# Rescheduling projection, output matmuls and gate-input delivery inside the GRU scan steps

A Trainium2 kernel in raw Bass, reviewed for correctness before it was run.

## The reference

~~~python
import numpy as np
import jax
import jax.numpy as jnp
def _softmax(x, axis=-1):
    return jax.nn.softmax(x, axis=axis)
def _gelu(x):
    return jax.nn.gelu(x, approximate=True)
def _silu(x):
    return jax.nn.silu(x)
def _sigmoid(x):
    return jax.nn.sigmoid(x)
def _layernorm(x, axis=-1, eps=1e-05):
    m = jnp.mean(x, axis=axis, keepdims=True)
    v = jnp.var(x, axis=axis, keepdims=True)
    return (x - m) / jnp.sqrt(v + eps)
def _scatter_add(tgt, idx, src, axis=0):
    return tgt.at[idx].add(src)
def _segment_sum(src, seg, n):
    return jax.ops.segment_sum(src, seg, n)
kernel_name = 'mk_cond_resid_d2_seqx_r4_f08289'
def setup_inputs(seed: int=0):
    np.random.seed(seed)
    _w = jnp.asarray
    def _rec_inputs():
        import jax
        import jax.numpy as jnp
        _rk = jax.random.key(seed)
        x = -0.0002928 + 1 * jax.random.normal(jax.random.fold_in(_rk, 1), (8, 512, 256), jnp.float32)
        _lenS = 512 - jax.random.randint(jax.random.fold_in(_rk, 7), (8,), 0, max(1, 512 // 4) + 1, jnp.int32)
        _lenS2 = 512 - jax.random.randint(jax.random.fold_in(_rk, 8), (8,), 0, max(1, 512 // 4) + 1, jnp.int32)
        cond_1024 = 0.0061147 + 1.02565 * jax.random.normal(jax.random.fold_in(_rk, 11), (8, 256), jnp.float32)
        return (x, cond_1024)
    x, cond_1024 = _rec_inputs()
    def _L0_cond_setup():
        import jax, jax.numpy as jnp
        import numpy as np
        D, HS, HE, E, K = (256, 512, 256, 8, 2)
        B, T = (4, 256)
        N_SHARED = 1
        key = jax.random.key(seed)
        ks = jax.random.split(key, 9)
        g = lambda k, shape, s: jax.random.normal(k, shape, jnp.float32) * s
        return {'x': g(ks[0], (B, T, D), 1.0), 't_emb': g(ks[1], (B, D), 1.0), 'router_W': g(ks[2], (2 * D, E), 0.01), 'router_bias': jnp.zeros((E,), jnp.float32), 'w1': g(ks[3], (D, HS), 0.02), 'w3': g(ks[4], (D, HS), 0.02), 'w2': g(ks[5], (HS, D), 0.02), 'W1e': g(ks[6], (E, D, HE), 0.02), 'W2e': g(ks[7], (E, HE, D), 0.02)}
    _L0_cond_all = _L0_cond_setup()
    _L0_cond_in = {k: v for k, v in _L0_cond_all.items() if k in ('router_W', 'router_bias', 'w1', 'w3', 'w2', 'W1e', 'W2e')}
    del _L0_cond_all
    def _L1_cond_setup():
        import jax, jax.numpy as jnp
        import numpy as np
        B, T, C = (64, 128, 256)
        key = jax.random.key(seed)
        ks = jax.random.split(key, 17)
        s_in = 1.0 / np.sqrt(C)
        def lin(kw, kb, fan_in):
            s = 1.0 / np.sqrt(fan_in)
            W = jax.random.uniform(kw, (C, fan_in), jnp.float32, -s, s)
            b = jax.random.uniform(kb, (C,), jnp.float32, -s, s)
            return (W, b)
        Wxz, bxz = lin(ks[0], ks[1], C)
        Whz, bhz = lin(ks[2], ks[3], C)
        Wxr, bxr = lin(ks[4], ks[5], C)
        Whr, bhr = lin(ks[6], ks[7], C)
        Wxh, bxh = lin(ks[8], ks[9], C)
        Whh, bhh = lin(ks[10], ks[11], C)
        Whq, bhq = lin(ks[12], ks[13], C)
        X = jax.random.normal(ks[14], (B, T, C), jnp.float32)
        h0 = jax.random.normal(ks[15], (B, C), jnp.float32)
        return {'X': X, 'h0': h0, 'Wxz': Wxz, 'bxz': bxz, 'Whz': Whz, 'bhz': bhz, 'Wxr': Wxr, 'bxr': bxr, 'Whr': Whr, 'bhr': bhr, 'Wxh': Wxh, 'bxh': bxh, 'Whh': Whh, 'bhh': bhh, 'Whq': Whq, 'bhq': bhq}
    _L1_cond_all = _L1_cond_setup()
    _L1_cond_in = {k: v for k, v in _L1_cond_all.items() if k in ('Wxz', 'bxz', 'Whz', 'bhz', 'Wxr', 'bxr', 'Whr', 'bhr', 'Wxh', 'bxh', 'Whh', 'bhh', 'Whq', 'bhq')}
    del _L1_cond_all
    return {'x': x, 'cond_1024': cond_1024, 'L0_cond_router_W': _L0_cond_in['router_W'], 'L0_cond_router_bias': _L0_cond_in['router_bias'], 'L0_cond_w1': _L0_cond_in['w1'], 'L0_cond_w3': _L0_cond_in['w3'], 'L0_cond_w2': _L0_cond_in['w2'], 'L0_cond_W1e': _L0_cond_in['W1e'], 'L0_cond_W2e': _L0_cond_in['W2e'], 'L1_cond_Wxz': _L1_cond_in['Wxz'], 'L1_cond_bxz': _L1_cond_in['bxz'], 'L1_cond_Whz': _L1_cond_in['Whz'], 'L1_cond_bhz': _L1_cond_in['bhz'], 'L1_cond_Wxr': _L1_cond_in['Wxr'], 'L1_cond_bxr': _L1_cond_in['bxr'], 'L1_cond_Whr': _L1_cond_in['Whr'], 'L1_cond_bhr': _L1_cond_in['bhr'], 'L1_cond_Wxh': _L1_cond_in['Wxh'], 'L1_cond_bxh': _L1_cond_in['bxh'], 'L1_cond_Whh': _L1_cond_in['Whh'], 'L1_cond_bhh': _L1_cond_in['bhh'], 'L1_cond_Whq': _L1_cond_in['Whq'], 'L1_cond_bhq': _L1_cond_in['bhq']}
def reference(x, cond_1024, L0_cond_router_W, L0_cond_router_bias, L0_cond_w1, L0_cond_w3, L0_cond_w2, L0_cond_W1e, L0_cond_W2e, L1_cond_Wxz, L1_cond_bxz, L1_cond_Whz, L1_cond_bhz, L1_cond_Wxr, L1_cond_bxr, L1_cond_Whr, L1_cond_bhr, L1_cond_Wxh, L1_cond_bxh, L1_cond_Whh, L1_cond_bhh, L1_cond_Whq, L1_cond_bhq):
    import jax
    import jax.numpy as jnp
    def _L0_cond_ref(x, t_emb, router_W, router_bias, w1, w3, w2, W1e, W2e):
        import jax, jax.numpy as jnp
        import numpy as np
        D, HS, HE, E, K = (256, 512, 256, 8, 2)
        B, T = (4, 256)
        N_SHARED = 1
        Bb, Tt, C = x.shape
        xf = x.reshape(-1, C)
        tf = jnp.broadcast_to(t_emb[:, None, :], (Bb, Tt, C)).reshape(-1, C)
        N = xf.shape[0]
        shared = jax.nn.silu(xf @ w1) * (xf @ w3) @ w2
        s = jax.nn.sigmoid((jnp.concatenate([xf, tf], axis=-1) @ router_W).astype(jnp.float32))
        sel_scores = s + router_bias
        _, topk_idx = jax.lax.top_k(sel_scores, K)
        s_sel = jnp.take_along_axis(s, topk_idx, axis=1)
        denom = s_sel.sum(axis=1, keepdims=True)
        gates = jnp.where(denom > 1e-09, s_sel / (denom + 1e-09), 1.0 / K).astype(x.dtype)
        combine = jnp.zeros((N, E), x.dtype).at[jnp.arange(N)[:, None], topk_idx].add(gates)
        h = jax.nn.gelu(jnp.einsum('nc,ech->enh', xf, W1e), approximate=False)
        y = jnp.einsum('enh,ehc->enc', h, W2e)
        routed = jnp.einsum('ne,enc->nc', combine, y)
        return ((shared + routed) / (N_SHARED + K)).reshape(Bb, Tt, C)
    def _L1_cond_ref(X, h0, Wxz, bxz, Whz, bhz, Wxr, bxr, Whr, bhr, Wxh, bxh, Whh, bhh, Whq, bhq):
        import jax, jax.numpy as jnp
        import numpy as np
        B, T, C = (64, 128, 256)
        Xz = jnp.einsum('btc,hc->tbh', X, Wxz) + bxz
        Xr = jnp.einsum('btc,hc->tbh', X, Wxr) + bxr
        Xh = jnp.einsum('btc,hc->tbh', X, Wxh) + bxh
        def step(H, xs):
            xz, xr, xh = xs
            Z = jax.nn.sigmoid(xz + H @ Whz.T + bhz)
            R = jax.nn.sigmoid(xr + H @ Whr.T + bhr)
            H_tilda = jnp.tanh(xh + R * H @ Whh.T + bhh)
            H_new = Z * H + (1.0 - Z) * H_tilda
            Y = H_new @ Whq.T + bhq
            return (H_new, Y)
        _, Ys = jax.lax.scan(step, h0, (Xz, Xr, Xh))
        return jnp.transpose(Ys, (1, 0, 2))
    x = x + _L0_cond_ref(x, cond_1024, L0_cond_router_W, L0_cond_router_bias, L0_cond_w1, L0_cond_w3, L0_cond_w2, L0_cond_W1e, L0_cond_W2e)
    x = x + _L1_cond_ref(x, cond_1024, L1_cond_Wxz, L1_cond_bxz, L1_cond_Whz, L1_cond_bhz, L1_cond_Wxr, L1_cond_bxr, L1_cond_Whr, L1_cond_bhr, L1_cond_Wxh, L1_cond_bxh, L1_cond_Whh, L1_cond_bhh, L1_cond_Whq, L1_cond_bhq)
    return x
_drawn_inputs = setup_inputs
def setup_inputs(seed=0):
    import zlib
    import numpy as np
    out = dict(_drawn_inputs(seed))
    spreads = {'L0_cond_router_bias': (0.0, 0.554)}
    factors = {'cond_1024': 2.983,
     'L0_cond_router_W': 8.0,
     'L0_cond_w1': 7.149,
     'L0_cond_w3': 7.03,
     'L0_cond_w2': 7.05,
     'L0_cond_W1e': 4.449,
     'L0_cond_W2e': 4.341,
     'L1_cond_bxz': 47.982,
     'L1_cond_Whz': 4.074,
     'L1_cond_bhz': 52.178,
     'L1_cond_Wxr': 40.356,
     'L1_cond_bxr': 64.0,
     'L1_cond_Whr': 64.0,
     'L1_cond_bhr': 64.0,
     'L1_cond_bxh': 20.631,
     'L1_cond_bhh': 21.956,
     'L1_cond_Whh': 3.397,
     'L1_cond_bhq': 5.762}
    for name, (base, spread) in spreads.items():
        noise = np.random.default_rng([zlib.crc32(name.encode()), seed]).standard_normal(out[name].shape)
        drawn = base * np.exp(spread * noise) if base else spread * noise
        out[name] = jnp.asarray(drawn.astype(out[name].dtype))
    for name, factor in factors.items():
        out[name] = (out[name] * factor).astype(out[name].dtype)
    return out
~~~

## The kernel before

This version passed the check below.

Parts that the change does not touch are left out, as marked.

~~~python
import concourse.bass as bass
from concourse import mybir
from contextlib import ExitStack
def moe_then_gru(nc, x, cond, router_w, router_b, w1, w3, w2, we1, we2,
                 wxz, bxz, whz, bhz, wxr, bxr, whr, bhr, wxh, bxh, whh, bhh, whq, bhq, out):
    F32 = mybir.dt.float32
    F32R = mybir.dt.float32r
    ALU = mybir.AluOpType
    ACT = mybir.ActivationFunctionType
    AX = mybir.AxisListType
    B, T, C = x.shape
    P = 128
    TS = P // B
    NT = T // TS
    KC = C // P
    HS = w1.shape[1]
    NE = we1.shape[0]
    HE = we1.shape[2]
    NSH = HS // P
    NUP = NSH + NE
    NDN = 1 + NE
    NG = 4
    GW = C // NG
    Q = 32
    NI = GW // Q
    GATES = 3
    RW = GATES * GW
    PAIR = 2 * P
    XRING = NT // 2
    FEW = 2
    TOP_K = 2
    SHARE = 1.0 / (1 + TOP_K)
    HALF = TS // 2
    AHEAD = 3
    ctx = ExitStack()
    with ctx:
        def sb(name, shape, dtype=F32):
            return ctx.enter_context(nc.sbuf_tensor(name, shape, dtype))
        def sem(name):
            return ctx.enter_context(nc.semaphore(name))
# ... lines 41 to 109 left out
        r_bank = ctx.enter_context(nc.psum_tensor("r_bank", [P, 512], F32))
        zc_bank = ctx.enter_context(nc.psum_tensor("zc_bank", [P, 512], F32))
        up_ps = [ctx.enter_context(nc.psum_tensor(f"up_ps{i}", [P, 512], F32)) for i in range(2)]
        dn_ps = [ctx.enter_context(nc.psum_tensor(f"dn_ps{i}", [P, 512], F32)) for i in range(2)]
        misc = ctx.enter_context(nc.psum_tensor("misc", [P, 512], F32))
        aux = ctx.enter_context(nc.psum_tensor("aux", [P, 512], F32))
        r_ps, z_ps, c_ps = r_bank[:, 0:GW], zc_bank[:, 0:GW], zc_bank[:, GW:2 * GW]
        tr_ps = [r_bank, zc_bank]
        by_group = nc.dram_tensor("gate_inputs_by_group", [NG, P, RW], F32, kind="Internal").ap()
# ... lines 119 to 156 left out
        xp_stored = [sem(f"xp_stored{q}") for q in range(2)]
        xs_first = sem("xs_first")
        xs_second = sem("xs_second")
        xs_step = [sem(f"xs_step{s}") for s in range(AHEAD)]
        bits_set = sem("bits_set")
        xs_zeroed = sem("xs_zeroed")
        seeded_r = sem("seeded_r")
        seeded_zc = sem("seeded_zc")
# ... lines 165 to 189 left out
        EARLY = 4
        WEIGHTS = [(0, "x", 0), (2, "x", 1), (4, "x", 2), (1, "h", 0), (3, "h", 1), (5, "h", 2), (6, "q", 0)]
        WSCALE = {"x": [1.0, 1.0, 1.0], "h": [1.0, 1.0, 0.5], "q": [1.0]}
        HEAD_TR = [("x", 0), ("x", 1), ("cond", 0)]
        ROUND_TR = [[], [], [("w", 0), ("w", 1)], [("w", 2)], [("w", 3), ("w", 4)], [("w", 5), ("w", 6)], [], []]
        GROUPS = HEAD_TR + sum(ROUND_TR, [])
        NTR = len(GROUPS)
        WEIGHTS_DONE = GROUPS.index(("w", len(WEIGHTS) - 1)) + 1
# ... lines 198 to 200 left out
        LDR, LDX, LDH = 16 * 3, 16 * 3, 16 * 4
        LDB = 16 * (2 * GATES + 1)
        COLS = [slice(i * GW, (i + 1) * GW) for i in range(GATES)]
        def w13_cols(half):
            return slice(half * HS // 2, (half + 1) * HS // 2)
        def in_round(e):
            sizes = [len(HEAD_TR)] + [len(r) for r in ROUND_TR]
            return range(sum(sizes[:e + 1]), sum(sizes[:e + 2]))
        def evacuate(m):
# ... lines 210 to 213 left out
            if kind == "cond":
                return condT[:, :, :].rearrange("p k t -> p (k t)"), src[:, 0:C], 1.0
            _, part, gate = WEIGHTS[i]
            s = WSCALE[part][gate]
            if part == "x":
                return wxT[:, :, :, COLS[gate]], src[:, 0:KC * C].rearrange("p (k j n) -> p k j n", k=KC, j=NG), s
            if part == "h":
                return whT[:, gate, :, :].rearrange("p k c -> p (k c)"), src[:, 0:KC * C], s
            return wqT[:, :, :].rearrange("p k c -> p (k c)"), src[:, 0:KC * C], s
        def sig(p):
            return first_sig if p == 0 else later_sig
        UNITS = [~0, ~1, ~2, ~3] + list(range(NE))
        NGR = 1 + NE
        UP_MM = 2 * KC * 3
        SPAN = 2 * TS
        FIRST_STEP = 7
        FIRST_R = SPAN - FIRST_STEP - TS
        NPAIR = NT // 2
        PIECES = 2
        PCOLS = GATES * C // PIECES
        PROJ1 = {2: (-2, 0, 0), 3: (-2, 0, 1), 4: (-2, 1, 0), 5: (-2, 1, 1), 18: (-1, 0, 0), 19: (-1, 0, 1), 20: (-1, 1, 0), 21: (-1, 1, 1)}
        X1_2 = {1: -2, 17: -1}
        OUT2 = {2: -4, 18: -3}
        LAST_DOWN2 = {0: -2, 16: -1}
        UP_ORDER = [SPAN - 1] + [r for r in range(SPAN - 1) if r not in OUT2 and r not in LAST_DOWN2]
        SHARED_UP = {3: 4, 6: 7, 8: 9, 10: 11, 12: 13, 24: 25, 26: 27, 28: 29}
        BOTH, EVEN_TILE, ODD_TILE = (0, 2), (0, 1), (1, 2)
        UP_GAP2, begin = {}, 0
        for r in UP_ORDER:
            end = begin + (3 if r in X1_2 else 5)
            UP_GAP2[r] = [(m, BOTH) for m in range(begin, end)]
            begin = end
            if r in SHARED_UP:
                halved = begin
                UP_GAP2[r].append((halved, EVEN_TILE))
                begin += 1
            elif r in SHARED_UP.values():
                UP_GAP2[r].append((halved, ODD_TILE))
        assert begin == len(UNITS) * UP_MM
        def chunks_of(g):
            return NSH if g == 0 else HE // P
        def in_slots(kind, i, tile, count):
            return [(kind, i, tile, part, 0, 2) for part in range(count)]
        FIRST_HALVES = [(0, k, h) for k in range(chunks_of(0)) for h in range(2)]
        NEXT_HALVES = [(g, k, h) for g in range(1, NGR - 1) for k in range(chunks_of(g)) for h in range(2)]
        DOWNS1 = {r: [] for r in range(SPAN)}
        GAP2 = {r: [] for r in range(SPAN)}
        def place_downs(r, tile, halves):
            for g, k in dict.fromkeys(half[:2] for half in halves):
                taken = [half[2] for half in halves if half[:2] == (g, k)]
                DOWNS1[r].append(("down", g, tile, k, taken[0], taken[-1] + 1))
        for base, here in ((22, 0), (6, -1)):
            for i in range(10):
                place_downs(base + i, here, NEXT_HALVES[3 * i:3 * i + 3])
        for early, here, later in ((15, 0, 0), (SPAN - 1, -1, 1)):
            place_downs(early, later, FIRST_HALVES[0:2])
            for i in range(2):
                place_downs((early + 1 + i) % SPAN, here, FIRST_HALVES[3 * i + 2:3 * i + 5])
        for r, tile in OUT2.items():
            GAP2[r] = in_slots("out", 0, tile, NI)
        for r, tile in LAST_DOWN2.items():
            GAP2[r] = in_slots("down", NE, tile, HE // P)
        ADD2 = {0: [(8, -2)], 1: [(0, -1)], 7: [(1, -1)], 8: [(2, -1)], 9: [(3, -1)], 11: [(4, -1)], 12: [(5, -1)], 13: [(6, -1)], 15: [(7, -1)],
                16: [(8, -1)], 17: [(0, 0)], 23: [(1, 0)], 24: [(2, 0)], 25: [(3, 0)], 27: [(4, 0)], 28: [(5, 0)], 29: [(6, 0)], 31: [(7, 0)]}
        UP_ACT2 = {3: 0, 6: 1, 8: 2, 10: 3, 13: 4, 15: 5, 20: 6, 22: 7, 24: 8, 26: 9, 28: 10, 31: 11}
        SILU1 = {4: 0, 7: 1, 9: 2, 11: 3}
        HIDDEN1 = {5: 0, 8: 1, 10: 2, 12: 3}
        HIDDEN_SOONER = (8, 10)
        UP_ACT2_FIRST = {9: 2, 12: 3, 15: 4, 18: 5, 20: 6, 23: 7, 25: 8, 27: 9, 29: 10, 31: 11}
        SILU1_FIRST = {10: 2, 13: 3}
        HIDDEN1_FIRST = {11: 2, 14: 3}
        def first_or(p, first, later):
            return first if p == 1 else later
        BIAS2 = {3: (0, -2), 5: (1, -2), 19: (0, -1), 21: (1, -1)}
        FINISH2 = {2: -4, 18: -3}
        BIASED1 = {3: -3, 19: -2}
        LATE_XT2 = {14: 0, 20: 1}
        X_HIGH2, X_LOW2 = 21, 22
        LOGITS2 = {15: (0, 0), 19: (0, 1), 21: (1, 0), 23: (1, 1)}
        BASE1, TANH1 = 24, 25
        ROUTE_AHEAD1 = [r for r in range(26, SPAN) for _ in range(2)]
        ROUTE1 = [0, 1, 2, 6, 13, 14, 15, 16, 17, 18, 20, 21]
        FIRST_UPS = 30
        UP_FIRST, begin = {}, FIRST_UPS
        for r in [r for r in range(FIRST_R, SPAN - 1) if r not in LAST_DOWN2]:
            end = begin + (3 if r in X1_2 else 5 if r in LOGITS2 or r in (12, 13, 14, 25, 29) else 6)
            UP_FIRST[r] = [(m, BOTH) for m in range(begin, end)]
            begin = end
        assert begin == len(UNITS) * UP_MM
        def ups_of(pair, r):
            return UP_FIRST.get(r, ()) if pair == 1 and FIRST_R <= r < SPAN - 1 else UP_GAP2.get(r, ()) if 0 <= pair < NPAIR else ()
        LATE_LOADS = NG * 2 * KC + 1
        def place_xT(t):
            return t if t < EARLY else EARLY + t % 4
        def pair_xT(p):
            at = place_xT(2 * p)
            return xT_all[:, at:at + 2, :, :].rearrange("p n k t -> p (n k t)")
        def x_of(t):
# ... lines 312 to 314 left out
        def down_bank(g):
            return dn_ps[0] if g % 2 == 1 or g == NE else dn_ps[1]
        def place_of(n, s):
            sp = s + TS * ((n + 1) % 2)
            return (n + 1) // 2 + (sp >= FIRST_STEP), (sp - FIRST_STEP) % SPAN
        def stages(n):
            return 0 <= n < NT, 0 <= n + 1 < NT, 0 <= n - 1 < NT
        def x1_bank(t):
            return misc if t % 2 == 0 else aux
        def last_bank(h):
            return misc if h else aux
        def iterations(body):
            for n in range(NT + 1):
# ... lines 328 to 330 left out
        def _(sp):
# ... lines 332 to 334 left out
            def load_gru(r, loaded):
                sp.dma_start(raw[r][:, :, :], gru_w[r].rearrange("(o p) c -> p o c", p=P)).then_inc(loaded, 16)
            load_x(0, slice(0, 1))
            for half in range(2):
                cols = w13_cols(half)
                sp.dma_start(w1_raw[:, :, cols], w1[:, cols].rearrange("(k p) h -> p k h", p=P)).then_inc(ld_w13[half][0], 16)
            def load_we1(i):
                some = slice(FEW * i, FEW * (i + 1))
                sp.dma_start(we1_raw[:, some], we1[some].rearrange("e (k p) h -> p e k h", p=P)).then_inc(ld_we1[i], 16)
            def load_we2(i):
                some = slice(FEW * i, FEW * (i + 1))
                sp.dma_start(we2_sb[:, some], we2[some].rearrange("e (k p) c -> p e k c", p=P)).then_inc(ld_we2[i], 16)
            load_x(1, slice(2, EARLY))
            sp.dma_start(rw_sb[:, :, :], router_w.rearrange("(k p) e -> p k e", p=P)).then_inc(ld_router, 16)
            sp.dma_start(cond_tok[:, :], cond.rearrange("b (a c) -> b a c", a=1).to_broadcast([B, TS, C])).then_inc(ld_router, 16)
# ... lines 350 to 353 left out
            load_we1(1)
            for r, part, _ in WEIGHTS:
                if part == "x":
                    load_gru(r, ld_gru_x)
            load_we1(2)
            load_we2(1)
            for r, part, _ in WEIGHTS:
                if part != "x":
                    load_gru(r, ld_gru_h)
            load_we1(3)
            load_we2(2)
            load_we2(3)
            sp.wait_ge(consts_ready, 1)
            for j in range(NG):
                sp.dma_start(h0_rows[Q * j:Q * j + B, :, :], cond[:, GW * j:GW * (j + 1)].rearrange("b (i q) -> b i q", i=NI)).then_inc(ld_h0, 16)
            for gate in range(GATES):
# ... lines 370 to 372 left out
            def load_late(t):
                for j in range(NG):
                    for b in range(2):
                        for k in range(KC):
                            src = x[b::2, t * TS:(t + 1) * TS, k * P + Q * j:k * P + Q * (j + 1)].rearrange("i t c -> t i c")
                            sp.dma_start(x_blocks[Q * j + TS * b:Q * j + TS * (b + 1), t % 2, k, :]
                                         .rearrange("t (i c) -> t i c", i=NG), src).then_inc(ld_late[t % 2], 16)
                sp.dma_start(x_of(t), x[:, t * TS:(t + 1) * TS, :]).then_inc(ld_late[t % 2], 16)
            load_late(EARLY)
            def store_inputs(t, q):
                groups = slice(q * NG // PIECES, (q + 1) * NG // PIECES)
                sp.wait_ge(xp_ready, PIECES * t + q + 1)
                sp.dma_start(by_group[groups, :, :].rearrange("j p c -> p j c"), xproj[:, groups, :]).then_inc(xp_stored[q], 16)
            def gate_rows(q, begin, end, done):
                for j in range(q * NG // PIECES, (q + 1) * NG // PIECES):
                    src = by_group[j, :, :].rearrange("(b t) c -> b t c", b=B)[:, begin:end, :]
                    sp.dma_start(xs[Q * j:Q * j + B, begin:end, :], src).then_inc(done, 16)
            def step_rows(s, q):
                for j in range(q * NG // PIECES, (q + 1) * NG // PIECES):
                    sp.dma_start(xs[Q * j:Q * j + B, s, :], xproj[s::TS, j, :]).then_inc(xs_step[s], 16)
            def deliver(t, q):
                sp.wait_ge(xp_ready, PIECES * t + q + 1)
                step_rows(0, q)
                store_inputs(t, q)
                for s in range(1, AHEAD):
                    step_rows(s, q)
            sp.wait_ge(xs_zeroed, 1)
            for q in range(PIECES):
                deliver(0, q)
            for q in range(PIECES):
                sp.wait_ge(xp_stored[q], 16)
                gate_rows(q, AHEAD, HALF, xs_first)
            for q in range(PIECES):
                gate_rows(q, HALF, TS, xs_second)
            load_late(EARLY + 1)
            sp.wait_ge(shared_ready, NSH)
            sp.wait_ge(we1_split, NE)
            def store_out(t):
                sp.wait_ge(y_ready, t + 1)
                sp.dma_start(out[:, t * TS:(t + 1) * TS, :], y_out[:, :]).then_inc(out_stored, 16)
            def store_last():
                for h in range(2):
                    cols = slice(h * P, (h + 1) * P)
                    sp.wait_ge(y_ready, NT + h)
                    sp.dma_start(out[:, (NT - 1) * TS:NT * TS, cols], y_out[:, cols]).then_inc(out_stored, 16)
            def body(n, scan, proj, outs):
                if n % 2 == 0 and n > 0:
                    store_out(n - 2)
                if proj:
                    sp.wait_ge(xs_second, 16 * NG * (n + 1))
                    sp.wait_ge(seeded_zc, TS * n + HALF)
                    for q in range(PIECES):
                        deliver(n + 1, q)
                    for q in range(PIECES):
                        sp.wait_ge(xp_stored[q], 16 * (n + 2))
                        gate_rows(q, AHEAD, HALF, xs_first)
                if n % 2 == 0 and 0 < n < NT:
                    store_out(n - 1)
                if proj:
                    sp.wait_ge(seeded_zc, TS * (n + 1))
                    for q in range(PIECES):
                        gate_rows(q, HALF, TS, xs_second)
                if n % 2 == 0 and n + EARLY + 2 < NT:
                    sp.wait_ge(late_xT_ready, n + 2)
                    load_late(n + EARLY + 2)
                    load_late(n + EARLY + 3)
            iterations(body)
            store_last()
            sp.wait_ge(out_stored, 16 * (NT + 1))
        @block.gpsimd
        def _(pool):
# ... lines 444 to 454 left out
            for r, w in ordered.items():
                for o in range(KC):
                    pool.tensor_copy(w[:, o, :].rearrange("p (i j c) -> p i j c", i=NI, j=NG),
                                     raw[r][:, o, :].rearrange("p (j i c) -> p i j c", j=NG, i=NI)).then_inc(ordered_done, 1)
            pool.wait_ge(tr_done, WEIGHTS_DONE)
            pool.memset(xs, 0.0).then_inc(xs_zeroed, 1)
        @block.scalar
        def _(act):
# ... lines 463 to 466 left out
            def take_round(e):
                for m in in_round(e):
                    if m % 2 == 0:
                        take(m)
            def score_tanh(i, tiles):
                act.wait_ge(logits_ready, i + 1)
                act.activation(score[:, tiles, :], logits[:, tiles, :], ACT.Tanh, scale=0.5).then_inc(score_ready, 1)
# ... lines 474 to 512 left out
            def keep_states(t):
                act.wait_ge(hT_ready, NI * (TS * (t + 1) + 1))
                if t > 0:
                    act.wait_ge(y_done, t)
                act.activation(yst[:, :, :].rearrange("p i (b t) -> p i b t", b=B),
                               hist[:, :, :, :, 1].rearrange("p t i b -> p i b t"), ACT.Copy).then_inc(yst_ready, 1)
            def keep_all_but_last():
# ... lines 520 to 545 left out
            consume_up(0, 3)
            score_tanh(0, slice(0, EARLY))
            for e in range(NE):
                consume_up(0, NSH + e)
# ... lines 550 to 558 left out
            consume_up(1, 1)
            act.wait_ge(xs_step[0], 16 * NG)
            seed_r(0, 0)
            seed_zc(0, 0)
            def body(n, scan, proj, outs):
                for s in range(TS):
                    p, r = place_of(n, s)
                    last = s + 1 == TS
                    after = (n, s + 1) if scan and not last else (n + 1, 0) if proj and last else None
                    if scan:
                        for i in range(NI):
                            if i == 0:
                                act.wait_ge(r_done, TS * n + s + 1)
                            act.activation(t_r[:, i, :], r_ps[:, i * Q:(i + 1) * Q], ACT.Tanh, scale=0.5).then_inc(tr_ready, 1)
                        act.wait_ge(z_done, TS * n + s + 1)
                        act.activation(t_z[:, :, :].rearrange("p i q -> p (i q)"), z_ps, ACT.Tanh, scale=0.5).then_inc(tz_ready, 1)
                    if after:
                        if after[1] < AHEAD:
                            act.wait_ge(xs_step[after[1]], 16 * NG * (after[0] + 1))
                        if after[1] == AHEAD:
                            act.wait_ge(xs_first, 16 * NG * (n + 1))
                        if after[1] == HALF:
                            act.wait_ge(xs_second, 16 * NG * (n + 1))
                        seed_r(*after)
                    if scan:
                        act.wait_ge(tz_ready, TS * n + s + 1)
                        act.activation(a_row[:, :, :], t_z[:, :, :], ACT.Copy, bias=0.5, scale=-0.5).then_inc(a_ready, 1)
                    if outs and n < NT and s == 0:
                        keep_states(n - 1)
                    if EARLY <= 2 * p + 2 < NT and r == TANH1:
                        score_tanh(p, slice(2 * p + 2, 2 * p + 4))
                    if scan:
                        for i in range(NI):
                            if i == 0:
                                act.wait_ge(c_done, TS * n + s + 1)
                            act.activation(t_h[:, i, :], c_ps[:, i * Q:(i + 1) * Q], ACT.Tanh, scale=-1.0).then_inc(th_ready, 1)
                    if (n, s) == (NT - 1, TS - 1):
                        keep_all_but_last()
                    if after:
                        seed_zc(*after)
                    if 0 <= p < NPAIR and r in first_or(p, UP_ACT2_FIRST, UP_ACT2):
                        consume_up(p, first_or(p, UP_ACT2_FIRST, UP_ACT2)[r])
                    if 0 < p + 1 < NPAIR and r == X_HIGH2:
                        split_x(p + 1)
                    if 0 < p <= NPAIR and r in X1_2:
                        copy_x1T(2 * p + X1_2[r])
            iterations(body)
        @block.vector
        def _(dve):
            chain = [0]
            def link(ins):
                chain[0] += 1
                ins.then_inc(dve_setup, 1)
                dve.wait_ge(dve_setup, chain[0])
            def over_tiles(a, tiles):
# ... lines 614 to 658 left out
            def gate_biases():
                dve.wait_ge(ld_bias, LDB)
                for gate in range(GATES):
                    x_part, h_part = (b[:, gate, :].rearrange("p (j n) -> p j n", j=NG) for b in (bias_x, bias_h))
                    dve.tensor_tensor(bias_rows[:, :, COLS[gate]], x_part, h_part, ALU.add).then_inc(bias_ready, 1)
            def shared_silu(p, u):
# ... lines 665 to 695 left out
            def add_bias(t, q):
                dve.wait_ge(xp_done, PIECES * t + q + 1)
                if t > 0:
                    dve.wait_ge(xp_stored[q], 16 * t)
# ... lines 700 to 702 left out
                dve.tensor_tensor(xproj[:, :, :].rearrange("p j c -> p (j c)")[:, cols], dn_ps[q][:, 0:PCOLS],
                                  bias_rows[:, :, :].rearrange("p j c -> p (j c)")[:, cols], ALU.add).then_inc(xp_ready, 1)
            def add_output_bias(t):
                dve.wait_ge(x1T_done, t + 1)
                dve.tensor_tensor(x_of(t), x_of(t), bias_q[:, :], ALU.add).then_inc(x1_biased, 1)
            def finish_out(t):
                dve.wait_ge(y_done, t + 1)
                dve.wait_ge(x1_biased, t + 1)
                if t > 0:
                    dve.wait_ge(out_stored, 16 * t)
                dve.tensor_tensor(y_out[:, :], aux[:, 0:C], x_of(t), ALU.add).then_inc(y_ready, 1)
            def finish_last():
                for i in range(NI):
# ... lines 716 to 726 left out
            def late_xT(t):
                dve.wait_ge(ld_late[t % 2], 16 * LATE_LOADS * ((t - EARLY) // 2 + 1))
                dve.transpose(xT_all[:, place_xT(t), :, :].rearrange("p k t -> p (k t)"),
                              x_blocks[:, t % 2, :, :].rearrange("p k t -> p (k t)")).then_inc(late_xT_ready, 1)
# ... lines 731 to 757 left out
            for e in range(2, NE):
# ... lines 759 to 763 left out
                if e == 5:
                    dve.wait_ge(ld_h0, 16 * NG)
                    link(dve.transpose(h0T[:, :, :].rearrange("p i q -> p (i q)"), h0_rows[:, :, :].rearrange("p i q -> p (i q)")))
                    for i in range(NI):
# ... lines 768 to 783 left out
            def late_routing(p, r):
# ... lines 785 to 792 left out
                if EARLY <= first_tile < NT:
                    ops = route(slice(first_tile, first_tile + 2))
                    assert len(ops) == len(ROUTE_AHEAD1) + len(ROUTE1)
                    for at, place in enumerate(places):
                        if place == r:
                            ops[before + at]()
            def body(n, scan, proj, outs):
                for s in range(TS):
                    old = hist[:, (s - 1) % TS, :, :, 1]
# ... lines 802 to 849 left out
        def _(pe):
            pe.wait_ge(zeros_ready, 1)
            def warm(count):
                for _ in range(count):
                    pe.matmul(aux[:, 0:P], zeros[:, :], zeros[:, :], start=True, stop=True).then_inc(warmed, 1)
            def transposes(m):
                kind, i = GROUPS[m]
# ... lines 857 to 872 left out
                for at, blk in enumerate(blocks):
                    last = pe.transpose(tr_ps[m % 2][:, at * P:(at + 1) * P], blk, ident[:, :])
                last.then_inc(tr_done, 1)
            def early_logits():
                pe.wait_ge(tr_act, 2)
# ... lines 878 to 880 left out
                for i in range(EARLY):
                    for k in range(KC):
                        last = product(misc, i * NE, NE, xT_all[:, i, k, :], rw_sb[:, k, :], k == 0, k == KC - 1)
                last.then_inc(logits_done, 1)
            def set_bits():
                pe.wait_ge(tr_act, (NTR + 1) // 2)
                pe.wait_ge(tr_dve, NTR // 2)
                for ps in (r_bank, zc_bank):
                    pe.matmul(ps[:, 0:2 * GW], zeros[:, :], zeros[:, 0:2 * GW], start=True, stop=True).then_inc(bits_set, 1)
            def product(ps, col, cols, lhsT, rhs, first, last):
                for j in reversed(range(NG)):
                    done = pe.matmul(ps[Q * j:Q * (j + 1), col:col + cols], lhsT[:, Q * j:Q * (j + 1)], rhs,
                                     start=first, stop=last, tile_position=(0, Q * j), skip_group_check=True)
                return done
            def up(p, m, tiles=(0, 2)):
# ... lines 896 to 914 left out
                else:
                    w = (we1_low if low_w else we1_high)[:, u, k, half * P:(half + 1) * P]
                begin, end = tiles
                done = pe.matmul(up_ps[place % 2][:, half * PAIR + begin * P:half * PAIR + end * P], w,
                                 (x_low if low_x else x_high)[:, p % 2, begin:end, k, :],
                                 start=(m % UP_MM == 0), stop=(m % (3 * KC) == 3 * KC - 1), skip_group_check=True)
                if m % UP_MM == UP_MM - 1:
                    done.then_inc(up_done, 1)
            def full_product(ps, cols, lhsT, rhs, first, last):
                return pe.matmul(ps[:, 0:cols], lhsT, rhs, start=first, stop=last, skip_group_check=True)
            def down(t, g, k, begin=0, end=2, full=False):
                cols = slice((t % 2) * P, (t % 2 + 1) * P)
                if k == 0 and begin == 0:
                    if g == 0 and t > 0:
                        pe.wait_ge(acc_done, turn(t - 1, NE - 2) + 1)
                    if g in (1, 2) and t > 0:
                        pe.wait_ge(xp_ready, PIECES * (t - 1) + g)
                    elif g == NE:
                        pe.wait_ge(acc_done, turn(t, NE - 1) + 1)
# ... lines 934 to 941 left out
                if g == 0:
                    if t % 2 == 0 and begin == 0:
                        pe.wait_ge(shared_ready, NSH * (t // 2) + k + 1)
                    lhsT, w = hid[:, k, cols], w2_sb[:, k, :]
                else:
                    lhsT, w = hid_e[:, g - 1, k, cols], we2_sb[:, g - 1, k, :]
                if full:
                    done = full_product(down_bank(g)[:, begin * P:], (end - begin) * P, lhsT, w[:, begin * P:end * P], k == 0 and begin == 0, k == chunks_of(g) - 1)
                else:
                    done = product(down_bank(g), begin * P, (end - begin) * P, lhsT, w[:, begin * P:end * P],
                                   k == 0 and begin == 0, k == chunks_of(g) - 1)
                if k == chunks_of(g) - 1 and end == 2:
                    done.then_inc(dn_done, 1)
            def transpose_x1(t):
                pe.wait_ge(acc_done, turn(t, NGR - 1) + 1)
                if t < 2:
                    pe.wait_ge(logits_ready, 1)
                if t >= EARLY - 2 and t % 2 == 0 and t + 2 < NT:
                    pe.wait_ge(logits_ready, t // 2 + 1)
                if t % 2 == 1 and t > 1:
# ... lines 962 to 964 left out
                done.then_inc(x1T_done, 1)
            def project(t, q, k, full=False):
                if k == 0:
                    if q == 1 and t + 1 < NT:
# ... lines 969 to 972 left out
                if full:
                    done = full_product(dn_ps[q], PCOLS, x1T[:, t % 2, k, :], rhs, k == 0, k == KC - 1)
                else:
                    done = product(dn_ps[q], 0, PCOLS, x1T[:, t % 2, k, :], rhs, k == 0, k == KC - 1)
                if k == KC - 1:
                    done.then_inc(xp_done, 1)
            def tile_logits(t, k):
                if k == 0:
                    pe.wait_ge(late_xT_ready, t - EARLY + 1)
                done = product(misc, t % 2 * NE, NE, xT_all[:, place_xT(t), k, :], rw_sb[:, k, :], k == 0, k == KC - 1)
                if t % 2 == 1 and k == KC - 1:
                    done.then_inc(logits_done, 1)
            def output(t, i):
                if i == 0:
                    pe.wait_ge(yst_ready, t + 1)
                    if t % 2 == 1 and t + 2 < NT:
                        pe.wait_ge(x1T_ready[1], (t + 3) // 2)
                    elif t == 0:
                        pe.wait_ge(x1T_ready[1], 1)
                    else:
                        pe.wait_ge(y_ready, t)
                done = product(aux, 0, C, yst[:, i, :], wqT[:, i, :], i == 0, i == NI - 1)
                if i == NI - 1:
                    done.then_inc(y_done, 1)
            def last_output():
                pe.wait_ge(y_ready, NT - 1)
                pe.wait_ge(yst_ready, NT)
                for h in range(2):
                    for i in range(NI):
                        pe.wait_ge(last_kept, i + 1)
                        done = product(last_bank(h), 0, P, yst[:, i, :], wqT[:, i, h * P:(h + 1) * P], i == 0, i == NI - 1)
                    done.then_inc(y_done, 1)
            def fill_up(p, r, scan):
                if r in PROJ1 and 0 <= 2 * p + PROJ1[r][0] < NT:
                    tile, q, k = PROJ1[r]
                    project(2 * p + tile, q, k)
                else:
                    downs = [(2 * p + tile, g, k, begin, end) for _, g, tile, k, begin, end in DOWNS1[r] if 0 <= 2 * p + tile < NT]
                    for piece in downs:
                        down(*piece)
                    if scan and not downs:
                        keep_busy()
            def fill_rest(p, r, scan):
                if r in X1_2 and 0 <= 2 * p + X1_2[r] < NT:
                    transpose_x1(2 * p + X1_2[r])
                pair = p + 1 if r == UP_ORDER[0] else p
                ups = ups_of(pair, r)
                for m, tiles in ups:
                    up(pair, m, tiles)
                for kind, g, tile, part, begin, end in GAP2[r]:
                    t = 2 * p + tile
                    if kind == "down" and 0 <= t < NT:
                        down(t, g, part, begin, end)
                    elif kind == "out" and 0 <= t < NT - 1:
                        output(t, part)
                if scan and r in UP_GAP2 and not ups:
                    keep_busy()
                if r in LOGITS2 and EARLY <= 2 * p + 2 + LOGITS2[r][0] < NT:
                    tile_logits(2 * p + 2 + LOGITS2[r][0], LOGITS2[r][1])
            def gate_product(ps, gate, lhsT, k):
                for j in reversed(range(NG)):
                    done = pe.matmul(ps[Q * j:Q * j + B, :], lhsT[:, k, :], whT[:, gate, k, j * GW:(j + 1) * GW], start=False,
                                     stop=(k == NI - 1), tile_position=(0, Q * j), skip_group_check=True)
                return done
            def keep_busy():
                pe.wait_ge(gelu_ready, NE * NPAIR - 1)
                for k in range(KC):
# ... lines 1040 to 1048 left out
            def first_unit():
                for half in range(2):
                    for low_w, low_x in ((0, 0), (0, 1), (1, 0)):
                        for k in range(KC):
                            if k == 0 and not low_w and not low_x:
                                if half == 0:
                                    pe.wait_ge(x_high_ready, 1)
# ... lines 1056 to 1061 left out
                            done = pe.matmul(up_ps[0][:, half * PAIR:(half + 1) * PAIR], w, (x_low if low_x else x_high)[:, 0, :, k, :],
                                             start=(half == 0 and k == 0 and not low_w and not low_x),
                                             stop=(k == KC - 1 and low_w == 1), skip_group_check=True)
                done.then_inc(up_done, 1)
# ... lines 1066 to 1077 left out
            for e in range(NE):
                unit(0, NSH + e)
                downs = [(0, e)]
                for at in range(max(len(ROUND_TR[e]), len(downs))):
                    if at < len(ROUND_TR[e]):
                        transposes(m)
                        m += 1
                    if at < len(downs):
                        whole_down(*downs[at])
            for k in range(NSH // 2):
                down(1, 0, k, full=True)
# ... lines 1089 to 1092 left out
            for m in range(UP_MM // 2):
                up(1, m)
            for q in range(PIECES):
                for k in range(KC):
                    project(0, q, k, full=True)
            for m in range(UP_MM // 2, 2 * UP_MM):
                up(1, m)
            set_bits()
            for r in range(6, FIRST_R):
                for _, g, tile, k, begin, end in DOWNS1[r]:
                    down(2 + tile, g, k, begin, end, full=True)
            for m in range(2 * UP_MM, FIRST_UPS):
                up(1, m)
            def body(n, scan, proj, outs):
                for s in range(TS):
                    hT = hist[:, (s - 1) % TS, :, :, 1]
# ... lines 1109 to 1132 left out
_INS = ['x', 'cond_1024', 'L0_cond_router_W', 'L0_cond_router_bias', 'L0_cond_w1', 'L0_cond_w3', 'L0_cond_w2',
# ... lines 1134 to 1136 left out
def kernel(**inputs):
# ... lines 1138 to 1142 left out
    for name in _INS:
        a = np.ascontiguousarray(inputs[name])
        arrays[f"in_{name}"] = a
        args.append(nc.dram_tensor(f"in_{name}", a.shape, mybir.dt.from_np(a.dtype), kind="ExternalInput").ap())
    args.append(nc.dram_tensor("out_0", arrays["in_x"].shape, mybir.dt.float32, kind="ExternalOutput").ap())
# ... lines 1148 to 1151 left out
~~~

## The change

The change evens out the filler work that the Tensor engine does between recurrent steps. The first half of each gate-input projection now finishes in one step, so its bias add can come earlier. The output product is split into column pieces over two places, `OUT2` and `OUT1`.
After tile 0, the Sync engine stores the projected inputs as soon as each half is ready. It then loads the whole first half of a tile from DRAM, instead of sending single step rows out of SBUF. The first pair's up-matmul and activation places are retuned to fit.

~~~diff
--- before.py
+++ after.py
@@ -230,11 +230,14 @@
         FIRST_R = SPAN - FIRST_STEP - TS
         NPAIR = NT // 2
         PIECES = 2
         PCOLS = GATES * C // PIECES
-        PROJ1 = {2: (-2, 0, 0), 3: (-2, 0, 1), 4: (-2, 1, 0), 5: (-2, 1, 1), 18: (-1, 0, 0), 19: (-1, 0, 1), 20: (-1, 1, 0), 21: (-1, 1, 1)}
+        PROJ1 = {2: (-2, 0, 0), 3: (-2, 1, 0), 4: (-2, 1, 1), 18: (-1, 0, 0), 19: (-1, 1, 0), 20: (-1, 1, 1)}
+        PROJ2 = {2: (-2, 0, 1), 18: (-1, 0, 1)}
         X1_2 = {1: -2, 17: -1}
         OUT2 = {2: -4, 18: -3}
+        OUT1 = {5: -4, 21: -3}
+        OUT2_PARTS, OUT1_PARTS = [(0, 1, 2)], [(0, 0, 1), (1, 0, 2)]
         LAST_DOWN2 = {0: -2, 16: -1}
         UP_ORDER = [SPAN - 1] + [r for r in range(SPAN - 1) if r not in OUT2 and r not in LAST_DOWN2]
         SHARED_UP = {3: 4, 6: 7, 8: 9, 10: 11, 12: 13, 24: 25, 26: 27, 28: 29}
         BOTH, EVEN_TILE, ODD_TILE = (0, 2), (0, 1), (1, 2)
@@ -269,35 +272,35 @@
             place_downs(early, later, FIRST_HALVES[0:2])
             for i in range(2):
                 place_downs((early + 1 + i) % SPAN, here, FIRST_HALVES[3 * i + 2:3 * i + 5])
         for r, tile in OUT2.items():
-            GAP2[r] = in_slots("out", 0, tile, NI)
+            GAP2[r] = [("out", 0, tile, *part) for part in OUT2_PARTS]
         for r, tile in LAST_DOWN2.items():
             GAP2[r] = in_slots("down", NE, tile, HE // P)
         ADD2 = {0: [(8, -2)], 1: [(0, -1)], 7: [(1, -1)], 8: [(2, -1)], 9: [(3, -1)], 11: [(4, -1)], 12: [(5, -1)], 13: [(6, -1)], 15: [(7, -1)],
                 16: [(8, -1)], 17: [(0, 0)], 23: [(1, 0)], 24: [(2, 0)], 25: [(3, 0)], 27: [(4, 0)], 28: [(5, 0)], 29: [(6, 0)], 31: [(7, 0)]}
         UP_ACT2 = {3: 0, 6: 1, 8: 2, 10: 3, 13: 4, 15: 5, 20: 6, 22: 7, 24: 8, 26: 9, 28: 10, 31: 11}
         SILU1 = {4: 0, 7: 1, 9: 2, 11: 3}
         HIDDEN1 = {5: 0, 8: 1, 10: 2, 12: 3}
         HIDDEN_SOONER = (8, 10)
-        UP_ACT2_FIRST = {9: 2, 12: 3, 15: 4, 18: 5, 20: 6, 23: 7, 25: 8, 27: 9, 29: 10, 31: 11}
-        SILU1_FIRST = {10: 2, 13: 3}
-        HIDDEN1_FIRST = {11: 2, 14: 3}
+        UP_ACT2_FIRST = {9: 2, 11: 3, 15: 4, 18: 5, 20: 6, 23: 7, 25: 8, 27: 9, 29: 10, 31: 11}
+        SILU1_FIRST = {10: 2, 12: 3}
+        HIDDEN1_FIRST = {11: 2, 13: 3}
         def first_or(p, first, later):
             return first if p == 1 else later
-        BIAS2 = {3: (0, -2), 5: (1, -2), 19: (0, -1), 21: (1, -1)}
-        FINISH2 = {2: -4, 18: -3}
+        BIAS2 = {2: (0, -2), 4: (1, -2), 18: (0, -1), 20: (1, -1)}
+        FINISH2 = {5: -4, 21: -3}
         BIASED1 = {3: -3, 19: -2}
-        LATE_XT2 = {14: 0, 20: 1}
+        LATE_XT2 = {14: 0, 19: 1}
         X_HIGH2, X_LOW2 = 21, 22
         LOGITS2 = {15: (0, 0), 19: (0, 1), 21: (1, 0), 23: (1, 1)}
         BASE1, TANH1 = 24, 25
         ROUTE_AHEAD1 = [r for r in range(26, SPAN) for _ in range(2)]
         ROUTE1 = [0, 1, 2, 6, 13, 14, 15, 16, 17, 18, 20, 21]
-        FIRST_UPS = 30
+        FIRST_UPS = 34
         UP_FIRST, begin = {}, FIRST_UPS
-        for r in [r for r in range(FIRST_R, SPAN - 1) if r not in LAST_DOWN2]:
-            end = begin + (3 if r in X1_2 else 5 if r in LOGITS2 or r in (12, 13, 14, 25, 29) else 6)
+        for r in [r for r in range(FIRST_R, SPAN - 1) if r not in LAST_DOWN2 and r not in PROJ2]:
+            end = begin + (3 if r in X1_2 else 5 if r in LOGITS2 or r in (12, 13, 14) else 6)
             UP_FIRST[r] = [(m, BOTH) for m in range(begin, end)]
             begin = end
         assert begin == len(UNITS) * UP_MM
         def ups_of(pair, r):
@@ -389,17 +392,15 @@
                     sp.dma_start(xs[Q * j:Q * j + B, begin:end, :], src).then_inc(done, 16)
             def step_rows(s, q):
                 for j in range(q * NG // PIECES, (q + 1) * NG // PIECES):
                     sp.dma_start(xs[Q * j:Q * j + B, s, :], xproj[s::TS, j, :]).then_inc(xs_step[s], 16)
-            def deliver(t, q):
-                sp.wait_ge(xp_ready, PIECES * t + q + 1)
+            sp.wait_ge(xs_zeroed, 1)
+            for q in range(PIECES):
+                sp.wait_ge(xp_ready, q + 1)
                 step_rows(0, q)
-                store_inputs(t, q)
+                store_inputs(0, q)
                 for s in range(1, AHEAD):
                     step_rows(s, q)
-            sp.wait_ge(xs_zeroed, 1)
-            for q in range(PIECES):
-                deliver(0, q)
             for q in range(PIECES):
                 sp.wait_ge(xp_stored[q], 16)
                 gate_rows(q, AHEAD, HALF, xs_first)
             for q in range(PIECES):
@@ -419,14 +420,14 @@
                 if n % 2 == 0 and n > 0:
                     store_out(n - 2)
                 if proj:
                     sp.wait_ge(xs_second, 16 * NG * (n + 1))
+                    for q in range(PIECES):
+                        store_inputs(n + 1, q)
                     sp.wait_ge(seeded_zc, TS * n + HALF)
                     for q in range(PIECES):
-                        deliver(n + 1, q)
-                    for q in range(PIECES):
                         sp.wait_ge(xp_stored[q], 16 * (n + 2))
-                        gate_rows(q, AHEAD, HALF, xs_first)
+                        gate_rows(q, 0, HALF, xs_first)
                 if n % 2 == 0 and 0 < n < NT:
                     store_out(n - 1)
                 if proj:
                     sp.wait_ge(seeded_zc, TS * (n + 1))
@@ -572,22 +573,22 @@
                             act.activation(t_r[:, i, :], r_ps[:, i * Q:(i + 1) * Q], ACT.Tanh, scale=0.5).then_inc(tr_ready, 1)
                         act.wait_ge(z_done, TS * n + s + 1)
                         act.activation(t_z[:, :, :].rearrange("p i q -> p (i q)"), z_ps, ACT.Tanh, scale=0.5).then_inc(tz_ready, 1)
                     if after:
-                        if after[1] < AHEAD:
-                            act.wait_ge(xs_step[after[1]], 16 * NG * (after[0] + 1))
-                        if after[1] == AHEAD:
-                            act.wait_ge(xs_first, 16 * NG * (n + 1))
-                        if after[1] == HALF:
+                        if n == 0 and 0 < s + 1 < AHEAD:
+                            act.wait_ge(xs_step[s + 1], 16 * NG)
+                        if n == 0 and s + 1 == AHEAD:
+                            act.wait_ge(xs_first, 16 * NG)
+                        if s + 1 == HALF:
                             act.wait_ge(xs_second, 16 * NG * (n + 1))
+                        if last:
+                            act.wait_ge(xs_first, 16 * NG * (n + 2))
                         seed_r(*after)
                     if scan:
                         act.wait_ge(tz_ready, TS * n + s + 1)
                         act.activation(a_row[:, :, :], t_z[:, :, :], ACT.Copy, bias=0.5, scale=-0.5).then_inc(a_ready, 1)
                     if outs and n < NT and s == 0:
                         keep_states(n - 1)
-                    if EARLY <= 2 * p + 2 < NT and r == TANH1:
-                        score_tanh(p, slice(2 * p + 2, 2 * p + 4))
                     if scan:
                         for i in range(NI):
                             if i == 0:
                                 act.wait_ge(c_done, TS * n + s + 1)
@@ -597,8 +598,10 @@
                     if after:
                         seed_zc(*after)
                     if 0 <= p < NPAIR and r in first_or(p, UP_ACT2_FIRST, UP_ACT2):
                         consume_up(p, first_or(p, UP_ACT2_FIRST, UP_ACT2)[r])
+                    if EARLY <= 2 * p + 2 < NT and r == TANH1:
+                        score_tanh(p, slice(2 * p + 2, 2 * p + 4))
                     if 0 < p + 1 < NPAIR and r == X_HIGH2:
                         split_x(p + 1)
                     if 0 < p <= NPAIR and r in X1_2:
                         copy_x1T(2 * p + X1_2[r])
@@ -981,19 +984,20 @@
                     pe.wait_ge(late_xT_ready, t - EARLY + 1)
                 done = product(misc, t % 2 * NE, NE, xT_all[:, place_xT(t), k, :], rw_sb[:, k, :], k == 0, k == KC - 1)
                 if t % 2 == 1 and k == KC - 1:
                     done.then_inc(logits_done, 1)
-            def output(t, i):
-                if i == 0:
+            def output(t, i, begin, end):
+                opens = (i, begin, end) == OUT2_PARTS[0]
+                if opens:
                     pe.wait_ge(yst_ready, t + 1)
                     if t % 2 == 1 and t + 2 < NT:
                         pe.wait_ge(x1T_ready[1], (t + 3) // 2)
                     elif t == 0:
                         pe.wait_ge(x1T_ready[1], 1)
                     else:
                         pe.wait_ge(y_ready, t)
-                done = product(aux, 0, C, yst[:, i, :], wqT[:, i, :], i == 0, i == NI - 1)
-                if i == NI - 1:
+                done = product(aux, begin * P, (end - begin) * P, yst[:, i, :], wqT[:, i, begin * P:end * P], opens, i == NI - 1)
+                if (i, begin, end) == OUT1_PARTS[-1]:
                     done.then_inc(y_done, 1)
             def last_output():
                 pe.wait_ge(y_ready, NT - 1)
                 pe.wait_ge(yst_ready, NT)
@@ -1009,23 +1013,30 @@
                 else:
                     downs = [(2 * p + tile, g, k, begin, end) for _, g, tile, k, begin, end in DOWNS1[r] if 0 <= 2 * p + tile < NT]
                     for piece in downs:
                         down(*piece)
-                    if scan and not downs:
+                    outs = r in OUT1 and 0 <= 2 * p + OUT1[r] < NT - 1
+                    if outs:
+                        for part in OUT1_PARTS:
+                            output(2 * p + OUT1[r], *part)
+                    if scan and not downs and not outs:
                         keep_busy()
             def fill_rest(p, r, scan):
                 if r in X1_2 and 0 <= 2 * p + X1_2[r] < NT:
                     transpose_x1(2 * p + X1_2[r])
                 pair = p + 1 if r == UP_ORDER[0] else p
                 ups = ups_of(pair, r)
                 for m, tiles in ups:
                     up(pair, m, tiles)
+                if r in PROJ2 and 0 <= 2 * p + PROJ2[r][0] < NT:
+                    tile, q, k = PROJ2[r]
+                    project(2 * p + tile, q, k)
                 for kind, g, tile, part, begin, end in GAP2[r]:
                     t = 2 * p + tile
                     if kind == "down" and 0 <= t < NT:
                         down(t, g, part, begin, end)
                     elif kind == "out" and 0 <= t < NT - 1:
-                        output(t, part)
+                        output(t, part, begin, end)
                 if scan and r in UP_GAP2 and not ups:
                     keep_busy()
                 if r in LOGITS2 and EARLY <= 2 * p + 2 + LOGITS2[r][0] < NT:
                     tile_logits(2 * p + 2 + LOGITS2[r][0], LOGITS2[r][1])
~~~

## The check

The check is the build for the chip, then a run in the instruction-level simulator with its race detector on. The run must end, and the outputs must be finite and agree with the reference within bounds. The ways it can end:

A. it passes
B. a data race: two accesses to the same memory (SBUF, PSUM or DRAM) that nothing orders, a PSUM bank conflict among them
C. a semaphore race: a wait that different increments can meet, or an increment or clear that is not ordered with a wait and can change what the wait sees
D. deadlock or hang: instructions wait on each other for ever, whether the build finds the cycle, the simulator stops, or the run times out
E. NaN or inf turns up in an output or on the way
F. wrong values: finite, but they differ from the reference by more than the check allows
G. a read of memory that was never written or still holds another tile's data, or an access out of bounds
H. the build refuses the kernel: no space, an operand or instruction that the hardware rules do not allow, or a check of the builder such as low-precision accumulation
I. the chip stops the program with an error

## The review, before the run

Numbers used: NT=32, TS=16, SPAN=32, NPAIR=16, NE=8, FIRST_STEP=7, FIRST_R=9. `place_of` puts even n=2m at p=m+1, r=9..24. Odd n=2m+1 falls at p=m+1, r=25..31 and then p=m+2, r=0..8.

**Fallback branch of `fill_up` (least trusted).** The old `PROJ1` held r=5 and r=21; the new one holds 2, 3, 4, 18, 19 and 20. At r=5 and 21 the `else` branch now runs.
- `DOWNS1` is filled for r=6..17, 22..31, 0 and 1, so `DOWNS1[21]` is empty.
- `OUT1 = {5: -4, 21: -3}`. The first scan pass is p=1, and n=0, s=12 gives sp=28, so r=21. There `2 * p + OUT1[r]` is -1, and `outs` is False.
- `scan` is True, because `stages(0)` tests `0 <= n < NT`.
- `if scan and not downs and not outs:` therefore calls `keep_busy()`.
- That function begins with `pe.wait_ge(gelu_ready, NE * NPAIR - 1)`, a wait for 127.

`keep_busy` was meant for the tail, once every expert product has been issued. At n=0, pair 0 has given eight gelus, and pair 1 is only around its first experts. The remaining increments need `up` matmuls that stand later in the same Tensor queue.

The Tensor engine therefore never passes this wait. The Scalar and Vector engines stop on the next gate or hidden-state semaphores, and Sync stops on a later semaphore. Before the change, r=21 at p=1 held `(-1, 1, 1)`, tile 1, so the branch was not reached. r=5 is first scanned at p=2, where the tile is 0, so only r=21 fails. The shown code calls for no guard on p. The Tensor `body` is left out, but it is unchanged, and `fill_up` takes `scan` for exactly this test.

**The `aux` bank and split output.** The pieces are (0,1,2) with start, then (0,0,1), then (1,0,2). Start clears the written-bits of the whole bank in each quadrant, as the Trainium skill's PSUM page says. The lower half then overwrites, and the last piece adds to both halves. `transpose_x1` of odd tiles is at r=17, outside 2..5 and 18..21. `y_done` rises once per tile, on `OUT1_PARTS[-1]`. Safe.

**Projection order.** (q0,k0) and (q0,k1) both run at r=2 or 18, then q1 follows. Start and stop still go by k. `BIAS2` at 2/4 and 18/20 waits on `xp_done`, whose producer is issued in the same step. Safe in the shown code.

**`by_group` reuse.** `store_inputs(n + 1, q)` now precedes the `seeded_zc` wait. It still follows `xs_second` and `xp_ready`. The bias add at s=9 comes after recurrent steps whose seeds waited on `xs_first`, so the earlier DRAM reads are ordered before the overwrite.

**`xs` reuse.** `gate_rows(q, 0, HALF, xs_first)` waits for `seeded_zc` at TS*n+8, so steps 0..7 have been seeded. `xs_first` rises by 64 per tile, and the Scalar wait at the tile's end is 64*(n+2). `xs_step` is used for tile 0 only, with 64 per step. Counts agree.

**`xproj` reuse.** `add_bias` waits for `xp_stored[q]` at 16*t. Tile 0's direct row reads are ordered through the Scalar waits on `xs_step`. Safe.

**First-pair schedule.** `UP_FIRST` sums to 18+15+5+3+5+6+5+6+5+42=110, and 34+110=144=12*12, so the assertion holds. Unit 3 ends at m=47 in r=11, where its activation now stands. Later units alternate banks with their consumers in time.

**Other places.** `fill_rest` does not fall into `keep_busy` at r=18, because `UP_GAP2` leaves out r=2 and r=18. `score_tanh` only moves later within a step. Shapes and dtypes do not change, and the numerics keep the same products.

Chances: A 4%, B 2%, C 1%, D 88%, E 1%, F 2%, G 1%, H 1%, I 0%.
Forecast: D.

## The result

The version deadlocked.

~~~text
DeadlockException: Deadlock detected!
simulate(): machine quiescent with 33 timeline(s) still parked — deadlock:
  core 0 I-1512: parked on SemWait { wait: SyncWait { sync_type: semaphore, id: 170, ant_name: Some("c_done"), wait_mode: sem_ge_imm, wait_value: Some(13), wait_reg: None }, receive_overhead_ns: 8 }
  core 0 I-1513: parked on DeviceAcquire { device: Engine { engine: Activation, component: WAIT_STAGE }, role: OTHER, parts: DeviceParts { mask: 65535, mode: 0 } }
  core 0 I-1515: parked on DeviceAcquire { device: Engine { engine: Activation, component: WAIT_STAGE }, role: OTHER, parts: DeviceParts { mask: 65535, mode: 0 } }
  core 0 I-1517: parked on DeviceAcquire { device: Engine { engine: Activation, component: WAIT_STAGE }, role: OTHER, parts: DeviceParts { mask: 65535, mode: 0 } }
  core 0 I-1519: parked on DeviceAcquire { device: Engine { engine: Activation, component: WAIT_STAGE }, role: OTHER, parts: DeviceParts { mask: 65535, mode: 0 } }
  core 0 I-1520: parked on DeviceAcquire { device: Engine { engine: Activation, component: WAIT_STAGE }, role: OTHER, parts: DeviceParts { mask: 65535, mode: 0 } }
  core 0 I-1522: parked on DeviceAcquire { device: Engine { engine: Activation, component: WAIT_STAGE }, role: OTHER, parts: DeviceParts { mask: 65535, mode: 0 } }
  core 0 I-1524: parked on DeviceAcquire { device: Engine { engine: Activation, component: WAIT_STAGE }, role: OTHER, parts: DeviceParts { mask: 65535, mode: 0 } }
  core 0 I-1526: parked on DeviceAcquire { device: Engine { engine: Activation, component: WAIT_STAGE }, role: OTHER, parts: DeviceParts { mask: 65535, mode: 0 } }
  core 0 I-1533: parked on DeviceAcquire { device: Engine { engine: Activation, component: ISSUE_QUEUE }, role: OTHER, parts: DeviceParts { mask: 65535, mode: 0 } }
  core 0 I-166: parked on SemWait { wait: SyncWait { sync_type: semaphore, id: 160, ant_name: Some("seeded_zc"), wait_mode: sem_ge_imm, wait_value: Some(16), wait_reg: None }, receive_overhead_ns: 0 }
  core 0 I-22840: parked on DeviceAcquire { device: Engine { engine: PE, component: WAIT_STAGE }, role: OTHER, parts: DeviceParts { mask: 65535, mode: 0 } }
  core 0 I-22840: parked on SemWait { wait: SyncWait { sync_type: semaphore, id: 142, ant_name: Some("gelu_ready"), wait_mode: sem_ge_imm, wait_value: Some(127), wait_reg: None }, receive_overhead_ns: 29 }
  core 0 I-22841: parked on DeviceAcquire { device: Engine { engine: PE, component: WAIT_STAGE }, role: OTHER, parts: DeviceParts { mask: 65535, mode: 0 } 
~~~

## The repair

A later version passed the same check. Against the failing version:

~~~diff
--- before.py
+++ after.py
@@ -1012,19 +1012,19 @@
                     project(2 * p + tile, q, k)
                 else:
                     downs = [(2 * p + tile, g, k, begin, end) for _, g, tile, k, begin, end in DOWNS1[r] if 0 <= 2 * p + tile < NT]
                     for piece in downs:
                         down(*piece)
                     outs = r in OUT1 and 0 <= 2 * p + OUT1[r] < NT - 1
                     if outs:
                         for part in OUT1_PARTS:
                             output(2 * p + OUT1[r], *part)
-                    if scan and not downs and not outs:
+                    if scan and not downs and not outs and not (r in OUT1 and 2 * p + OUT1[r] < 0):
                         keep_busy()
             def fill_rest(p, r, scan):
                 if r in X1_2 and 0 <= 2 * p + X1_2[r] < NT:
                     transpose_x1(2 * p + X1_2[r])
                 pair = p + 1 if r == UP_ORDER[0] else p
                 ups = ups_of(pair, r)
                 for m, tiles in ups:
                     up(pair, m, tiles)
                 if r in PROJ2 and 0 <= 2 * p + PROJ2[r][0] < NT:
~~~

## Why

**The lines.** The change takes r=5 and r=21 out of `PROJ1` and puts them in `OUT1 = {5: -4, 21: -3}`. In `fill_up` both places now reach the `else` branch, which ends:

`if scan and not downs and not outs:`
`keep_busy()`

`keep_busy` opens with `pe.wait_ge(gelu_ready, NE * NPAIR - 1)`. With NE=8 and NPAIR=16 that is 127, the value in the tool's text.

**Which trip.** `place_of(0, 12)` gives sp=28, p=1, r=21.
- `PROJ1` has no entry for 21.
- `DOWNS1[21]` is empty, since the placed positions are 6 to 17, 22 to 31, 0 and 1.
- `2 * p + OUT1[r]` is 2-3 = -1, so `outs` is False.
- `scan` is True for n=0.

`keep_busy` is therefore emitted. No earlier scan step emits it. At p=1, r=9 to 17 have down pieces, r=18 to 20 have projections, and the `keep_busy` in `fill_rest` is held off by non-empty `ups` or by r not being in `UP_GAP2`.

Before the change, r=21 held `(-1, 1, 1)`. At p=1 that is tile 1, in range, so the branch was not taken.

**The order.**
- *Tensor queue:* the gate products of step 12 that Scalar has already passed come first. Then comes the wait for `gelu_ready` 127, then the product that raises `c_done` to 13, then the remaining up-matmuls. The Tensor body is left out, so the order within step 12 is inferred from where Scalar stopped.
- *Scalar queue:* at n=0, s=12 the waits for `r_done` and `z_done` come first. Then comes `act.wait_ge(c_done, TS * n + s + 1)`, which is 13, and after it the later `consume_up` calls.
- By r=20 pair 1 has consumed units 4, 5 and 6, which are three experts. With eight from pair 0 that is 11, if each expert unit raises `gelu_ready` once.

On that count Tensor, the first waiter, needs 116 more increments. They come from Scalar work standing behind the `c_done` wait. Scalar waits for a product standing behind Tensor's wait. That is the cycle.

The printed lines agree: `c_done` with value 13, `gelu_ready` with value 127, and `seeded_zc` with value 16. The last is `TS * (n + 1)` at n=0 in Sync's body, downstream of the stall.

**The repair.** One condition is added: `and not (r in OUT1 and 2 * p + OUT1[r] < 0)`. At p=1, r=21 the tile is -1, so nothing is emitted.

At every other scanned visit to 5 or 21 the tile is in range. r=21 runs p=1 to 16, giving -1 to 29. r=5 runs p=2 to 17, giving 0 to 30. `outs` is then True, so `fill_up` does not call `keep_busy` at these two places. `fill_rest` still calls it there in the tail, at p=16 and 17, where no up-matmuls are left.

This cures the fault. The unsatisfiable wait is no longer in the queue, and no real work is dropped, because tile -1 does not exist. The repaired version passed.

The split output, `PROJ2`, the new delivery order, the `xs_first` waits, the first-pair tables and the moved `score_tanh` all stay in the passing version, so none of them needed repair.

**Not settled.** Only part of the 33 parked timelines is printed. The exact count of `gelu_ready` at the stall is not shown. The rest of `keep_busy`, after its wait, is left out.

## On a chip

Yes: each engine works through its own instruction stream, and here the increments that one wait needs stand behind a second wait, which in turn needs work queued behind the first, so a chip would hang too. This rests on the code and on the Trainium skill's "Debugging Trainium Hangs", which gives an unsatisfiable set of semaphore waits as a cause of kernel hangs; no chip run is shown.

## The review in hindsight

The review was right in letter, line and trip. The deciding step was to follow the positions removed from `PROJ1` rather than only those added. It asked where r=21 goes at p=1, found the tile to be -1, and then read what the fallback does first: "a wait for 127".

It also closed the sister place, r=5, by noting that its first scanned visit is at p=2 with tile 0. The later run fits both: Scalar stands at `c_done` 13, which is n=0, s=12, and Tensor at `gelu_ready` 127.

The places it called safe, among them the split accumulation in `aux`, the earlier `store_inputs` and the `xs_first` counts, are kept unchanged in the version that passed.

## What to carry to other kernels

When an entry leaves a schedule table, follow that position into the `else` branch on the first and last trips, where an offset tile index can fall out of range. Where a filler starts with a wait for a late count, check that the work in its own queue that the count depends on stands ahead of it, and that no other engine's share of that work waits on something queued behind it. Test "nothing to do yet" apart from "nothing left to do": one condition for both put a wait meant for the tail into the first trip here.
